# A change to a kernel

A Trainium2 kernel in raw Bass. Each change is traced through the code before it is run; then its result is given, and at the end why.

## The inputs

The reference program's inputs, by name, type and shape:

~~~text
x: float32 [64, 64, 256]
cond_1024: float32 [64, 256]
L0_cond_Wx: float32 [256, 1024]
L0_cond_Wh: float32 [256, 1024]
L0_cond_b: float32 [1024]
L0_ffn_w_gate: float32 [768, 256]
L0_ffn_w_up: float32 [768, 256]
L0_ffn_w_down: float32 [256, 768]
L1_cond_Wx: float32 [256, 256]
L1_cond_Wh: float32 [256, 256]
L1_cond_b: float32 [256]
L1_ffn_router_w: float32 [256, 8]
L1_ffn_router_b: float32 [8]
L1_ffn_sw1: float32 [256, 512]
L1_ffn_sb1: float32 [512]
L1_ffn_sw2: float32 [512, 256]
L1_ffn_sb2: float32 [256]
L1_ffn_rw1: float32 [8, 256, 512]
L1_ffn_rb1: float32 [8, 512]
L1_ffn_rw2: float32 [8, 512, 256]
L1_ffn_rb2: float32 [8, 256]
~~~

## The kernel

This version passes the check below. Parts that the changes do not touch are left out, as marked.

~~~python
from contextlib import ExitStack
import concourse.bass as bass
from concourse import mybir
ALU = mybir.AluOpType
ACT = mybir.ActivationFunctionType
AX = mybir.AxisListType
F32 = mybir.dt.float32
F16 = mybir.dt.float16
I16 = mybir.dt.int16
U16 = mybir.dt.uint16
I32 = mybir.dt.int32
U32 = mybir.dt.uint32
ds = bass.ds
P = 128
N = 64
T = 64
D = 256
KD = D // P
SC = KD * N
TILES = T // 2
GATES = 4 * D
I0 = 768
IT = I0 // P
H1 = 512
HT = H1 // P
E = 8
SLOTS = E + 1
SUPERS = 8
SUPER_T = T // SUPERS
CH = 4
PAIRS = TILES // 2
NEXT = ((0, 1), (2, 3), (4,), (5,))
BLOCK = 1024
BLOCKS = CH * IT
WBLK = 32
PIECES = 3 * I0 // P
QMAX = 32767.0
TINY = 1e-12
WS = 256.0
BIAS_SLOTS0 = GATES // P
BIAS_SLOTS1 = D // P
GATE_ORDER = [2, 3, 0, 1, 6, 7, 4, 5]
XRING = 4
STEPS = 2 * XRING
EARLY_FILLS = 2
X_CHUNKS = (0, 2, 6, 12, 20, TILES)
REGION = T * N
TOP_K = 2
HALVES = 2
UROWS = HALVES * P
UNITS = T * N * TOP_K // UROWS + E - 1
DUMMY = E - 1
ROW = 2 * D + 2 * (SLOTS + 1)
W_AT = D
DST_AT = D + SLOTS
RING = 4
TURNS = -(-UNITS // RING)
LAST = UNITS - RING * (TURNS - 1)
NOWHERE = 1.0e6
K_DST, K_LANE, K_BASE, K_UNIT = 0, TILES, TILES + HALVES, TILES + HALVES + E
K_TRASH = K_UNIT + UNITS
K_COLS = K_TRASH + RING * HALVES
def mixed_layers(nc, a, rows_dram, out):
    with ExitStack() as ctx:
        def sb(name, shape, dt):
            return ctx.enter_context(nc.sbuf_tensor(name, shape, dt))
        def sem(name):
            return ctx.enter_context(nc.semaphore(name))
        ps = ctx.enter_context(nc.psum_tensor("ps", [P, 8, 512], F32))
# ... lines 70 to 82 left out
        tmp = sb("tmp", [P, 4096], F32)
# ... lines 84 to 108 left out
        before = sb("before", [P, E, E], F32)
# ... lines 110 to 117 left out
        w9x = sb("w9x", [P, 4, 3 * SLOTS], F16)
        cond_n = tmp[0:N, 0:D]
        sel0 = tmp[0:2 * BIAS_SLOTS0, 256:768].bitcast(F16)
        braw0 = tmp[0:2 * BIAS_SLOTS0, 768:896]
        bhi0 = tmp[0:2 * BIAS_SLOTS0, 896:960].bitcast(F16)
        brow0 = tmp[0:2 * BIAS_SLOTS0, 960:1024].bitcast(F16)
        w9t = tmp[0:3 * SLOTS, 3072:3328].bitcast(F16)
        cmp_a = tmp[:, 3584:3840].rearrange("p (t e j) -> p t e j", e=E, j=E)
        cmp_b = tmp[:, 3840:4096].rearrange("p (t e j) -> p t e j", e=E, j=E)
        hr = cstate[:, SC:2 * SC]
        b2_hi = cstate[0:3 * SLOTS, 0:D // 2].bitcast(F16)
        def part(start, cols):
            return big[:, start:start + cols]
# ... lines 131 to 136 left out
        wh_raw = part(10752, 2048)
        rx_raw = part(12800, 512)
        rh_raw = part(13312, 512)
        gc = part(13824, 4 * SC)
        og = part(14336, SC)
        cell = gc[:, 3 * SC:4 * SC]
        igfc = cstate[:, :]
        tc = part(14592, SC)
        hb = part(14720, 2 * SC).bitcast(F16).rearrange("p (s h c) -> p s h c", s=2, h=2)
        wd = part(15488, 512)
        w16 = part(16000, 256).bitcast(I16)
        hs = part(16384, T * SC)
        tmp_i = tmp[:, :].bitcast(I16)
        tmp_u = tmp[:, :].bitcast(U16)
        qb = [tmp_i[:, i * BLOCK:(i + 1) * BLOCK] for i in range(2)]
        sq = [tmp_u[:, (2 + i) * BLOCK:(3 + i) * BLOCK] for i in range(2)]
        x2h = [tmp[:, 2048 + 512 * i:2304 + 512 * i].bitcast(F16) for i in range(4)]
        x2l = [tmp[:, 2304 + 512 * i:2560 + 512 * i].bitcast(F16) for i in range(4)]
        xs = tmp[:, 1024:2048].bitcast(F16).rearrange("p (s h d) -> p s h d", s=XRING, h=2)
        xt = tmp[:, 2048:3072].bitcast(F16).rearrange("p (s h k c) -> p s h k c", s=XRING, h=2, k=KD)
        stage = tmp[:, 0:2048].rearrange("p (m c) -> p m c", m=2)
        hf = [tmp[:, 2048 + 512 * i:2560 + 512 * i] for i in range(2)]
        EXP = 4096
        H1_AT = SLOTS * EXP
        def h1(part_, ht):
            at = H1_AT + part_ * 2048 + ht * 512
            return big16[:, at:at + 512]
        rows = wt_h[:, :, :].rearrange("p q c -> p (q c)")[:, 0:4 * ROW].rearrange("p (t c) -> p t c", c=ROW)
        empty = wt_l[:, :, :].rearrange("p q c -> p (q c)")[:, 0:ROW]
        rows32 = wt_h[:, :, :].rearrange("p q c -> p (q c)")[:, 0:4 * ROW].bitcast(F32).rearrange(
            "p (t c) -> p t c", c=ROW // 2)
        empty32 = empty.bitcast(F32)
        spare = wt_l[:, :, :].rearrange("p q c -> p (q c)").bitcast(F32)[:, 512:]
        count = spare[:, 0:6 * E].rearrange("p (i e) -> p i e", e=E)
        place = spare[:, 48:48 + 4 * E].rearrange("p (t e) -> p t e", e=E)
        place_j = spare[:, 80:80 + 4 * TOP_K * E].rearrange("p (t j e) -> p t j e", j=TOP_K, e=E)
        tiles_i = spare[:, 144:144 + E].bitcast(I32)
# ... lines 174 to 181 left out
        XT = 2 * KD * UROWS
        xrt = [xl[:, u * XT:(u + 1) * XT] for u in range(RING)]
        H = HT * UROWS
        h1r = [xl[:, RING * XT + 2 * u * H:RING * XT + 2 * (u + 1) * H] for u in range(2)]
        hfr = [tmp[:, 2048 + u * H:2048 + (u + 1) * H] for u in range(2)]
        yr = [tmp[:, u * HALVES * D:(u + 1) * HALVES * D] for u in range(RING)]
        reached = tmp[:, 3328:3328 + UNITS * E].rearrange("p (i e) -> p i e", e=E)
        d_cond, d_wx, d_wh, d_b, d_ffn, d_rnn, d_moe_small, d_base = (
            sem(s) for s in ("d_cond", "d_wx", "d_wh", "d_b", "d_ffn", "d_rnn", "d_moe_small", "d_base"))
        d_stage = [sem("d_stage1"), sem("d_stage2")]
        d_x = [sem(f"d_x{i}") for i in range(len(X_CHUNKS) - 1)]
        const_step = sem("const_step")
        cond_t = sem("cond_t")
        prep_v = sem("prep_v")
        h_hi = sem("h_hi")
        h_lo = sem("h_lo")
        w0_hi = sem("w0_hi")
        f_done, ig_done, o_done = sem("f_done"), sem("ig_done"), sem("o_done")
        f_tanh, ig_tanh, o_tanh, c_tanh = sem("f_tanh"), sem("ig_tanh"), sem("o_tanh"), sem("c_tanh")
        fc_done, ig_prod, c_done, hs_done, hmax_done = (
            sem(s) for s in ("fc_done", "ig_prod", "c_done", "hs_done", "hmax_done"))
        x_split, x_used = sem("x_split"), sem("x_used")
        x_turned = [sem(f"x_turned{i}") for i in range(XRING)]
        wq_step = sem("wq_step")
        w_tr, wt_hi_done, wt_lo_done = sem("w_tr"), sem("wt_hi_done"), sem("wt_lo_done")
        m_col, m_row, m_top, m_all, m_step = (sem(s) for s in ("m_col", "m_row", "m_top", "m_all", "m_step"))
        xq_int, xq_hi, xq_lo = sem("xq_int"), sem("xq_hi"), sem("xq_lo")
        pair_done, pair_free_v, pair_free_a = sem("pair_done"), sem("pair_free_v"), sem("pair_free_a")
        gate_max = sem("gate_max")
        gate_q, gate_t, gate_s, gated, gated_max = (
            sem(s) for s in ("gate_q", "gate_t", "gate_s", "gated", "gated_max"))
        up_q, gated_q, prod, prod_max = sem("up_q"), sem("gated_q"), sem("prod"), sem("prod_max")
        o_int, o_hi, o_lo = sem("o_int"), sem("o_hi"), sem("o_lo")
        down, x2_new, x2_hi, x2_lo, x2_tr, x2_out = (
            sem(s) for s in ("down", "x2_new", "x2_hi", "x2_lo", "x2_tr", "x2_out"))
        e_hi, e_lo = sem("e_hi"), sem("e_lo")
        b1_tr, b1_ready = sem("b1_tr"), sem("b1_ready")
        r_sum, r_tanh, r_hi, r_lo = sem("r_sum"), sem("r_tanh"), sem("r_hi"), sem("r_lo")
        d_const, empty_made, d_rows = sem("d_const"), sem("empty_made"), sem("d_rows")
        d_fill = [sem(f"d_fill{e}") for e in range(E)]
        placed_sum, row_ps, row_copied, row_tail, row_idx, filled = (
# ... lines 223 to 233 left out
        CONSTS = 9
        PREP_X = 17
        PREP0 = 21
        PREP1 = PREP0 + 6
        ROUTE_STEPS = 19
        TABLE_STEPS = 16 + HALVES
# ... lines 240 to 242 left out
        def col(c):
            return sc[:, c:c + 1]
        def w0_parts():
            for hi, lo, raw, scale in ((wx_h, wx_l, wx_raw, WS), (wh_h, wh_l, wh_raw, WS / 2)):
                hv, lv, rv = (v.rearrange("p (k c) -> p k c", k=KD) for v in (hi, lo, raw))
                for c0, c1, f in ((0, 3 * D, 0.5), (3 * D, 4 * D, 1.0)):
                    yield hv[:, :, c0:c1], lv[:, :, c0:c1], rv[:, :, c0:c1], scale * f
# ... lines 250 to 253 left out
        def _(sp):
            sp.dma_start(cond_n[:, :], a["cond_1024"]).then_inc(d_cond, 16)
            def load_x(i):
                j0, j1 = X_CHUNKS[i:i + 2]
                for tt in range(2):
                    sp.dma_start(xn[tt * N:(tt + 1) * N, j0:j1, :],
                                 x_dram.rearrange("n (j tt) d -> tt n j d", tt=2)[tt, :, j0:j1, :]).then_inc(d_x[i], 16)
            load_x(0)
            for dst, name, done in ((wx_raw, "L0_cond_Wx", d_wx), (wh_raw, "L0_cond_Wh", d_wh)):
                sp.dma_start(dst.rearrange("p (k c) -> p k c", k=KD),
                             a[name].rearrange("(k p) c -> p k c", p=P)).then_inc(done, 16)
            def turn_x(j):
                sp.wait_ge(x_split, 2 * j + 2)
                if j >= XRING:
                    sp.wait_ge(x_used, j - XRING + 1)
                sp.dma_start_transpose(xt[:, j % XRING, :, :, :].rearrange("p h k c -> p (h k) c"),
                                       xs[:, j % XRING, :, :].rearrange("p h d -> p (h d)")
                                       ).then_inc(x_turned[j % XRING], 16)
            load_x(1)
            for j in range(2):
# ... lines 274 to 307 left out
            def store_base(s):
                sp.wait_ge(added, 2 * s + 3)
                for tt in range(2):
                    sp.dma_start(out_rows[tt, :, 4 * s:4 * s + 4, :],
                                 xn[tt * N:(tt + 1) * N, 4 * s:4 * s + 4, :]).then_inc(d_base, 16)
# ... lines 313 to 327 left out
            def load(i, u):
                tile = sp.value_load(unit_i[0:1, 1, ds(i, 1)], min_val=0, max_val=E * REGION // UROWS + DUMMY - 1)
                sp.dma_start_transpose(xrt[u].bitcast(I16).rearrange("p (q r) -> p q r", r=UROWS),
                                       rows_dram.rearrange("(a r) c -> a r c", r=UROWS)[
                                           ds(tile, 1), :, 0:2 * D].rearrange("a r c -> (a r) c")).then_inc(u_turned[u], 16)
                sp.dma_start(xr[u][:, :, 2 * D:ROW].bitcast(I16),
                             rows_dram.rearrange("(a h p) c -> p a h c", h=HALVES, p=P)[
                                 :, ds(tile, 1), :, 2 * D:ROW].rearrange("p a h c -> p (a h) c")).then_inc(u_load[u], 16)
            def refill(g, u):
                sp.wait_ge(u_dst, RING * g + u - RING + 1)
                load(RING * g + u, u)
# ... lines 339 to 350 left out
        def _(pool):
            n = 0
            def step(ins):
                nonlocal n
                n += 1
                ins.then_inc(const_step, 1)
                pool.wait_ge(const_step, n)
# ... lines 358 to 363 left out
            def split_x(j):
                if j >= XRING:
                    pool.wait_ge(x_turned[j % XRING], 16 * (j // XRING))
                pool.tensor_copy(xs[:, j % XRING, 0, :], xn[:, j, :]).then_inc(x_split, 1)
                pool.wait_ge(x_split, 2 * j + 1)
                pool.tensor_tensor(xs[:, j % XRING, 1, :], xn[:, j, :], xs[:, j % XRING, 0, :],
                                   ALU.subtract).then_inc(x_split, 1)
# ... lines 371 to 390 left out
            pool.dma_start(rows_dram.rearrange("(a p) c -> p a c", p=P)[:, E * REGION // P:, :],
                           empty.bitcast(I16).unsqueeze(1).broadcast_to([P, DUMMY * HALVES, ROW])).then_inc(d_rows, 16)
            def to_rows(src, index, done):
                pool.indirect_dma_start(rows_dram[:, :], bass.IndirectOffsetOnAxis(index, 0), src, None,
                                        bounds_check=E * REGION - 1, oob_is_err=False).then_inc(done, 16)
            def superchunk_rows(s, between=None):
                pool.wait_ge(row_idx, s + 1)
                pool.wait_ge(row_tail, 2 * s + 2)
                pool.wait_ge(row_copied, 2 + 2 * s + 2)
                pool.sem_inc(rows_go, 1)
                for tt in range(4):
                    for j in range(TOP_K):
                        to_rows(rows[:, tt, :].bitcast(I16), row_j[:, tt, j:j + 1], d_rows)
                    if tt == 2 and between is not None:
                        pool.wait_ge(filled, HALVES)
                        fill(between)
            def fill(e):
                for h in range(HALVES):
                    to_rows(empty.bitcast(I16), fill_i[:, h * E + e:h * E + e + 1], d_fill[e])
# ... lines 410 to 414 left out
            def results(g, count):
                for u in range(count):
# ... lines 417 to 420 left out
                    for s in range(RING):
                        pool.wait_ge(u_out[s], (first + (RING - 1 - s)) // RING * (16 * HALVES) + OUT0)
                    pool.sem_inc(result_go, 1)
                    for h in range(HALVES):
                        at = HALVES * u + h
# ... lines 426 to 431 left out
                               empty32[:, 0:D].unsqueeze(1).broadcast_to([P, HALVES, D])).then_inc(u_out[u], OUT0)
            pool.wait_ge(table, TABLE_STEPS)
            pool.wait_ge(d_base, 16 * 2 * SUPERS)
            with pool.Fori(0, TURNS - 1) as g:
                results(g, RING)
            results(TURNS - 1, LAST)
            for u in range(RING):
                pool.wait_ge(u_out[u], OUT0 + 16 * HALVES * (TURNS if u < LAST else TURNS - 1))
        @block.tensor
        def _(pe):
            pe.wait_ge(const_step, 3)
            pe.wait_ge(d_cond, 16)
            for k in range(KD):
                mm = pe.transpose(ps[:, 6, k * N:(k + 1) * N], cond_n[:, k * P:(k + 1) * P], ident[0:N, 0:N])
            mm.then_inc(cond_t, 1)
            def gate_ps(par, s):
                bank, at = (0, s) if s < 2 else (2, s - 2) if s < 6 else (4, s - 6)
                return ps[:, bank + par, at * P:(at + 1) * P]
            def x_part(slot, par, half):
                for bank, s0, s1 in (((0, 0, 2), (2, 2, 6)) if half == 0 else ((4, 6, 8),)):
                    pe.matmul(ps[:, bank + par, 0:(s1 - s0) * P], brow0, sel0[:, s0 * P:s1 * P], start=True, stop=False,
                              skip_group_check=True)
                for s in range(4 * half, 4 * half + 4):
                    g = GATE_ORDER[s]
                    for k in range(KD):
                        cols = slice(k * GATES + g * P, k * GATES + (g + 1) * P)
                        for w, h in ((wx_h, 0), (wx_l, 0), (wx_h, 1)):
                            mm = pe.matmul(gate_ps(par, s), w[:, cols], xt[:, slot, h, k, :], start=False, stop=False,
                                           skip_group_check=True)
                if half:
                    mm.then_inc(x_used, 1)
            def h_part(t, u, par):
                def products(pairs, low):
                    for s, k in pairs:
                        g = GATE_ORDER[s]
                        cols = slice(k * GATES + g * P, k * GATES + (g + 1) * P)
                        for w in ((wh_h,) if low else (wh_h, wh_l)):
                            mm = pe.matmul(gate_ps(par, s)[:, u * N:(u + 1) * N], w[:, cols], hb[:, u, low, k * N:(k + 1) * N],
                                           start=False, stop=low == 1, skip_group_check=True)
                    return mm
                f, ig, o = ([(s, k) for s in slots for k in range(KD)] for slots in (range(2), range(2, 6), range(6, 8)))
                pe.wait_ge(h_hi, t + 1)
                products(f, 0)
                products(ig[:6], 0)
                pe.wait_ge(h_lo, t + 1)
                products(f, 1).then_inc(f_done, 1)
                products(ig[6:], 0)
                products(ig, 1).then_inc(ig_done, 1)
                products(o, 0)
                products(o, 1).then_inc(o_done, 1)
            def lstm_turn(i, pieces, last):
                for r in range(STEPS):
                    q, u = r // 2, r % 2
                    h_part(STEPS * i + r, u, q % 2)
                    if not (last and q == XRING - 1):
                        n = (q + 1) % XRING
                        if u == 0:
                            pe.wait_ge(x_turned[n], 16 * i + 16 * (1 + (q + 1) // XRING))
                        x_part(n, n % 2, u)
                    if r % 4 == 3 and r // 4 < len(pieces):
                        pe.wait_ge(wq_step, 5 * pieces[r // 4] + 5)
                        for c in range(4):
                            mm = pe.transpose(ps[:, 6, c * P:(c + 1) * P], wd[:, c * P:(c + 1) * P], ident[:, :])
                        mm.then_inc(w_tr, 1)
            pe.wait_ge(prep_v, PREP_X)
            pe.wait_ge(x_turned[0], 16)
            x_part(0, 0, 0)
            x_part(0, 0, 1)
            pe.wait_ge(prep_v, PREP0)
            with pe.Fori(0, 2) as i:
                lstm_turn(i, (), False)
            with pe.Fori(2, 6) as i:
                lstm_turn(i, (2 * i - 4, 2 * i - 3), False)
            lstm_turn(6, (8,), False)
            lstm_turn(7, (), True)
            def spread(n):
                pe.wait_ge(m_col, n + 1)
                pe.transpose(ps[0:1, 7, 0:P], colmax[:, n:n + 1], ident[:, :]).then_inc(m_row, 1)
                pe.wait_ge(m_top, n + 1)
                pe.matmul(ps[:, 7, 256 + n:257 + n], ones_row[:, :], top[:, n:n + 1],
                          start=True, stop=True).then_inc(m_all, 1)
            def ffn_pass(first_piece, free, before_=None, maxima=(), chunk_ready=None):
                def chunk(cc, first):
                    if chunk_ready is not None:
                        pe.wait_ge(chunk_ready, 2 * cc + 2)
                    for it in range(IT):
                        pe.wait_ge(free[0], free[1] + 1 + IT * cc + it)
                        if first and it < 3 and before_ is not None:
                            pe.wait_ge(before_, BLOCKS + 1 + it)
                        piece = first_piece + it
                        for half in range(2):
                            o = ps[:, 2 * (it % 3) + half, :]
                            r = [v[:, :, ds(16 * cc + 8 * half, 8), :] for v in (xh_v, xl_v)]
                            n = 0
                            for k in range(KD):
# ... lines 527 to 530 left out
                        mm.then_inc(pair_done, 1)
                        if first and it == 2:
                            for m in maxima:
                                spread(m)
# ... lines 535 to 543 left out
            def down_products(cc, j, it):
                pieces = slice(2 * IT + it // 2, 2 * IT + it // 2 + I0 // D + 1, I0 // D)
                cols = slice((it % 2) * P, (it % 2 + 1) * P)
                for h in range(2):
                    for w, x in ((wt_h, 0), (wt_l, 0), (wt_h, 1)):
                        at = (IT * cc + it) * 2 * BLOCK + x * BLOCK + (2 * j + h) * P
                        mm = pe.matmul(ps[:, j, h * D:(h + 1) * D], big16[:, ds(at, P)], w[:, pieces, cols],
                                       start=it == 0 and h == 0 and w is wt_h and x == 0,
                                       stop=it == IT - 1 and x == 1, skip_group_check=True)
                return mm
            def x2_transpose(n, j, first):
                pe.wait_ge(x2_lo, n + 1)
                if not (first and j < 2):
                    pe.wait_ge(x2_out, n - 1)
                for part_, v in enumerate((x2h[j], x2l[j])):
                    for k in range(KD):
                        for h in range(2):
                            at = part_ * 512 + k * 2 * P + h * P
                            mm = pe.transpose(ps[:, 4 + j % 2, :].bitcast(F16)[:, at:at + P],
                                              v[:, h * D + k * P:h * D + (k + 1) * P], ident16[:, :])
                mm.then_inc(x2_tr, 1)
            def down_turn(cc, first):
                for j in range(4):
                    n = 4 * cc + j
                    pe.wait_ge(x2_new, n - 3)
                    for it in range(IT):
                        if j == 0:
                            pe.wait_ge(o_lo, IT * cc + it + 1)
                        mm = down_products(cc, j, it)
                    mm.then_inc(down, 1)
                    x2_transpose(n - 4, j, first)
# ... lines 575 to 588 left out
            def rnn_step(t, first=False):
                if not first:
                    pe.wait_ge(r_hi, t)
                pe.matmul(ps[:, 6, 0:SC], brow1[:, :], sel1[:, :], start=True, stop=False, skip_group_check=True)
                def products(wh, wl, hi, lo, last):
                    for low in (0, 1):
                        for o in range(KD):
                            for k in range(KD):
                                cols = slice(k * D + o * P, k * D + (o + 1) * P)
                                for w in ((wh,) if low else (wh, wl)):
                                    mm = pe.matmul(ps[:, 6, o * N:(o + 1) * N], w[:, cols], (lo if low else hi)(k),
                                                   start=False, stop=last and low == 1, skip_group_check=True)
                    return mm
                def at(v, when):
                    return lambda k: v[:, ds(k * T * N + when * N, N)]
# ... lines 604 to 619 left out
            def superchunk(c, with_rnn):
                def rnn(r):
                    if with_rnn:
                        rnn_step(SUPER_T * c + SUPER_T + r)
                def tokens(v, tt, k):
                    return v[:, ds(k * T * N + (SUPER_T * c + 2 * tt) * N, P)]
                def router():
                    for tt in range(4):
                        n = 0
                        for k in range(KD):
                            for w, v in ((wr_h, xh), (wr_l, xh), (wr_h, xl)):
                                yield pe.matmul(ps[:, 7, tt * E:(tt + 1) * E], tokens(v, tt, k),
                                                w[:, k * E:(k + 1) * E], start=n == 0 and tt == 0, stop=n == 5,
                                                skip_group_check=True)
                                n += 1
# ... lines 635 to 637 left out
                for ht in range(HT):
# ... lines 639 to 650 left out
                    if ht == 0:
                        last.then_inc(route, 1)
                    mm.then_inc(up1, 1)
                    rnn(ht)
# ... lines 655 to 673 left out
                def down(tt):
                    n = 0
                    for ht in range(HT):
                        for hp, wp in ((0, 0), (0, 1), (1, 0)):
                            at = E * EXP + 2048 + wp * 1024 + ht * D
                            pe.matmul(ps[:, 4 + tt // 2, (tt % 2) * D:(tt % 2 + 1) * D],
                                      h1(hp, ht)[:, tt * P:(tt + 1) * P], big16[:, at:at + D],
                                      start=n == 0 and tt % 2 == 0, stop=False, skip_group_check=True)
                            n += 1
                def second_biases(b):
                    for tt in (2 * b, 2 * b + 1):
                        mm = pe.matmul(ps[:, 4 + b, (tt % 2) * D:(tt % 2 + 1) * D], w9t[:, tt * P:(tt + 1) * P],
                                       b2_x[:, :], start=False, stop=True, skip_group_check=True)
                    mm.then_inc(down1, 1)
# ... lines 688 to 719 left out
            def expert(i):
                return pe.value_load(unit_i[0:1, 0, ds(i, 1)], min_val=0, max_val=E)
            def unit_up(i, g, u, e):
                pe.wait_ge(u_turned[u], 16 * g + 16)
                for ht in range(HT):
# ... lines 725 to 727 left out
                    for k in range(KD):
                        for low, x in ((0, 0), (1, 0), (0, 1)):
                            at = (x * KD + k) * UROWS
                            mm = pe.matmul(ps[:, 2 * (u % 2) + ht // 2, (ht % 2) * UROWS:(ht % 2 + 1) * UROWS],
                                           big16[:, ds(e * EXP + low * 1024 + k * H1 + ht * P, P)],
                                           xrt[u][:, at:at + UROWS], start=n == 0 and ht % 2 == 0, stop=n == 5,
                                           skip_group_check=True)
                            n += 1
                    if ht % 2:
                        mm.then_inc(u_up, 1)
            def unit_down(i, u, e):
                pe.wait_ge(u_lo, 2 * i + 2)
                if not (isinstance(i, int) and i < 2):
                    pe.wait_ge(u_y, i - 1)
                n = 0
                for ht in range(HT):
                    for hp, wp in ((0, 0), (0, 1), (1, 0)):
                        for h in range(HALVES):
                            at = hp * H + ht * UROWS + h * P
                            mm = pe.matmul(ps[:, 6 + u % 2, h * D:(h + 1) * D], h1r[u % 2][:, at:at + P],
                                           big16[:, ds(e * EXP + 2048 + wp * 1024 + ht * D, D)],
                                           start=n == 0, stop=n >= 11 * HALVES, skip_group_check=True)
                            n += 1
                mm.then_inc(u_down, 1)
            unit_up(0, 0, 0, expert(0))
            def units(g, last):
                now = expert(RING * g)
                count = LAST if last else RING
                for u in range(count):
                    i = RING * g + u
                    if not (last and u + 1 >= count):
                        then = expert(i + 1)
                        unit_up(i + 1, g + (u + 1) // RING, (u + 1) % RING, then)
                    unit_down(i, u, now)
                    now = then
# ... lines 763 to 767 left out
        def _(act):
            b0 = a["L0_cond_b"].rearrange("(g c) -> g c", c=P)
            b1 = a["L1_cond_b"].rearrange("(g c) -> g c", c=P)
            for half in range(2):
                at = half * BIAS_SLOTS0
                act.dma_start(braw0[at:at + 2, :], b0[2:4, :]).then_inc(d_b, 16)
                act.dma_start(braw0[at + 2:at + 4, :], b0[0:2, :]).then_inc(d_b, 16)
                act.dma_start(braw0[at + 4:at + 6, :], b0[6:8, :]).then_inc(d_b, 16)
                act.dma_start(braw0[at + 6:at + 8, :], b0[4:6, :]).then_inc(d_b, 16)
                at = half * BIAS_SLOTS1
                act.dma_start(braw1[at:at + BIAS_SLOTS1, :], b1).then_inc(d_b, 16)
            act.sem_inc(pair_free_a, 3)
            act.sem_inc(gelu, 4)
            act.sem_inc(row_copied, 2)
            def of_step(bank, par, u, cols):
                return ps[:, bank + par, 0:cols].rearrange("p (g u n) -> p g u n", u=2, n=N)[:, :, u, :]
            def lstm_step(t, u, par):
                act.wait_ge(f_done, t + 1)
                act.activation(gc[:, 0:SC].rearrange("p (g n) -> p g n", n=N), of_step(0, par, u, 2 * P), ACT.Tanh,
                               scale=1 / WS).then_inc(f_tanh, 1)
                act.wait_ge(ig_done, t + 1)
                act.activation(gc[:, SC:3 * SC].rearrange("p (g n) -> p g n", n=N), of_step(2, par, u, 4 * P), ACT.Tanh,
                               scale=1 / WS).then_inc(ig_tanh, 1)
                act.wait_ge(o_done, t + 1)
                act.activation(og.rearrange("p (g n) -> p g n", n=N), of_step(4, par, u, 2 * P), ACT.Tanh,
                               scale=1 / WS).then_inc(o_tanh, 1)
                act.wait_ge(c_done, t + 1)
                act.activation(tc, cell, ACT.Tanh, scale=0.5).then_inc(c_tanh, 1)
            def lstm_turn(i, pieces):
                for r in range(STEPS):
                    lstm_step(STEPS * i + r, r % 2, r // 2 % 2)
                    if r % 4 == 3 and r // 4 < len(pieces):
                        w = pieces[r // 4]
                        act.wait_ge(w_tr, w + 1)
                        act.activation(wt_h[:, ds(2 * w, 2), :], ps[:, 6, :].rearrange("p (q c) -> p q c", q=2), ACT.Copy,
                                       scale=WS).then_inc(wt_hi_done, 1)
            act.wait_ge(d_wx, 16)
            for i, (hi, lo, raw, scale) in enumerate(w0_parts()):
                if i == 2:
                    act.wait_ge(d_wh, 16)
                act.activation(hi, raw, ACT.Copy, scale=scale).then_inc(w0_hi, 1)
            with act.Fori(0, 2) as i:
                lstm_turn(i, ())
            with act.Fori(2, 6) as i:
                lstm_turn(i, (2 * i - 4, 2 * i - 3))
            lstm_turn(6, (8,))
            lstm_turn(7, ())
            act.wait_ge(m_step, 2)
            for c in range(8):
                if c >= 2:
                    act.wait_ge(xq_lo, c - 1)
                act.activation(qb[c % 2], hs[:, c * BLOCK:(c + 1) * BLOCK], ACT.Copy, scale=col(C_IH)).then_inc(xq_int, 1)
            def pair(it):
                return ps[:, 2 * (it % 3):2 * (it % 3) + 2, :].rearrange("p b c -> p (b c)")
            def blk(p):
                return big[:, ds(p * BLOCK, BLOCK)]
            act.wait_ge(m_step, 4)
            act.wait_ge(xq_lo, 8)
            act.wait_ge(prep_v, PREP1)
            with act.Fori(0, CH) as cc:
                for it in range(IT):
                    act.wait_ge(pair_done, IT * cc + it + 1)
                    act.activation(blk(IT * cc + it), pair(it), ACT.Copy, scale=col(C_U)).then_inc(pair_free_a, 1)
            act.wait_ge(m_step, 9)
            act.wait_ge(pair_free_a, 3 + BLOCKS)
            with act.Fori(0, CH) as cc:
                for it in range(IT):
                    p = IT * cc + it
                    act.wait_ge(gated, p + 1)
                    act.activation(qb[it % 2], blk(p), ACT.Copy, scale=col(C_IG)).then_inc(gate_q, 1)
                    act.wait_ge(m_step, 8)
                    act.wait_ge(gate_q, p + 1)
                    act.activation(blk(p), qb[it % 2], ACT.Tanh, scale=col(C_SGH)).then_inc(gate_t, 1)
                    act.wait_ge(m_step, 8)
                    act.wait_ge(gate_t, p + 1)
                    act.activation(sq[it % 2], blk(p), ACT.Copy, bias=32768.0, scale=32768.0).then_inc(gate_s, 1)
            act.wait_ge(m_step, 18)
            with act.Fori(0, CH) as cc:
                for it in range(IT):
                    p = IT * cc + it
                    act.wait_ge(pair_done, 2 * BLOCKS + p + 1)
                    act.wait_ge(prod, p + 1)
                    act.activation(qb[it % 2], pair(it), ACT.Copy, scale=col(C_FU)).then_inc(pair_free_a, 1)
                    act.activation(tmp_i[:, (2 + it % 2) * BLOCK:(3 + it % 2) * BLOCK], blk(p), ACT.Copy,
                                   scale=col(C_F2)).then_inc(gated_q, 1)
            act.wait_ge(m_step, 23)
            def o_integers(p, it, first):
                if not first:
                    act.wait_ge(o_lo, p - 1)
                act.activation(qb[it % 2], blk(p), ACT.Copy, scale=col(C_F3)).then_inc(o_int, 1)
            def x2_high(n, j, first):
                act.wait_ge(x2_new, n + 1)
                if not first:
                    act.wait_ge(x2_tr, n - 3)
                act.activation(x2h[j], xn[:, ds(2 * n, 2), :].rearrange("p t c -> p (t c)"), ACT.Copy).then_inc(x2_hi, 1)
            def x2_transposed(n, j):
                act.wait_ge(x2_tr, n + 1)
                for part_, v in enumerate((xh, xl)):
                    ins = act.activation(v[:, :].rearrange("p (k c) -> p k c", k=KD)[:, :, ds(2 * n * P, 2 * P)],
                                         ps[:, 4 + j % 2, :].bitcast(F16)[:, part_ * 512:(part_ + 1) * 512].rearrange(
                                             "p (k c) -> p k c", k=KD), ACT.Copy)
                ins.then_inc(x2_out, 1)
            def down_turn(cc, first, last):
                for j in range(4):
                    n = 4 * cc + j
                    x2_high(n, j, first)
                    if not last:
                        for it in NEXT[j]:
                            o_integers(IT * cc + IT + it, it, False)
                    if not first:
                        x2_transposed(n - 4, j)
# ... lines 879 to 884 left out
            act.wait_ge(b1_tr, 1)
            act.activation(b1_t[:, :], ps[:, 7, 0:SLOTS * HT], ACT.Copy).then_inc(b1_ready, 1)
            act.wait_ge(b1_ready, 1)
            def rnn_tanh(t):
                act.wait_ge(r_sum, t + 1)
                act.activation(hr[:, :], ps[:, 6, 0:SC], ACT.Tanh, scale=1 / WS).then_inc(r_tanh, 1)
            def expert_high(q, e, m):
                act.wait_ge(d_stage[m], 16 * q + 16)
                act.activation(big16[:, ds(e * EXP + m * 2048, 1024)], stage[:, m, :], ACT.Copy,
                               scale=WS).then_inc(e_hi, 1)
# ... lines 895 to 901 left out
            def superchunk(c, with_rnn):
                def rnn(r):
                    if with_rnn:
                        rnn_tanh(SUPER_T * c + SUPER_T + r)
                def exponentials():
                    act.wait_ge(route_z, c + 1)
                    act.activation(ee[:, :, :], zz[:, :, :], ACT.Exp).then_inc(route_e, 1)
                def rows_out(b):
                    act.wait_ge(row_ps, 2 * c + b + 1)
                    act.wait_ge(d_rows, 16 + 128 * c)
                    act.activation(rows[:, 2 * b:2 * b + 2, 0:2 * D],
                                   ps[:, b, :].bitcast(F16).rearrange("p (t c) -> p t c", t=2),
                                   ACT.Copy).then_inc(row_copied, 1)
                if not with_rnn:
                    exponentials()
# ... lines 917 to 947 left out
            def unit_gelu(i, u):
                e = act.value_load(unit_i[0:1, 0, ds(i, 1)], min_val=0, max_val=E)
                for b in range(2):
                    act.wait_ge(u_up, 2 * i + b + 1)
                    if not (isinstance(i, int) and i < 2):
                        act.wait_ge(u_lo, 2 * i - 3 + b)
                    for ht in (2 * b, 2 * b + 1):
                        ins = act.activation(hfr[u % 2][:, ht * UROWS:(ht + 1) * UROWS],
                                             ps[:, 2 * (u % 2) + b, (ht % 2) * UROWS:(ht % 2 + 1) * UROWS], ACT.Gelu,
                                             scale=1 / WS, bias=b1_t[:, ds(HT * e + ht, 1)])
                    ins.then_inc(u_gelu, 1)
            unit_gelu(0, 0)
            def units(g, last):
                count = LAST if last else RING
                for u in range(count):
                    i = RING * g + u
                    if not (last and u + 1 >= count):
                        unit_gelu(i + 1, (u + 1) % RING)
# ... lines 966 to 970 left out
        def _(dve):
# ... lines 972 to 978 left out
            def prep(ins):
                nonlocal n_prep
                n_prep += 1
                ins.then_inc(prep_v, 1)
            def split(hi, lo, src, scale):
                prep(dve.tensor_scalar(hi, src, scale, None, ALU.mult))
                dve.wait_ge(prep_v, n_prep)
                prep(dve.scalar_tensor_tensor(out=lo, in0=src, scalar=scale, in1=hi, op0=ALU.mult, op1=ALU.subtract))
            prep(dve.memset(cell, 0.0))
            dve.wait_ge(const_step, 2)
            def selector(sel, neg, slots, width, scales):
                low, high = ident[0:2 * slots, 0:slots], ident[0:2 * slots, slots:2 * slots]
                v = sel[:, :].rearrange("q (s n) -> q s n", n=width)
                prep(dve.tensor_tensor(v, low.unsqueeze(2).broadcast_to([2 * slots, slots, width]),
                                       high.unsqueeze(2).broadcast_to([2 * slots, slots, width]), ALU.add))
                prep(dve.tensor_reduce(neg[:, :], high, AX.X, ALU.add))
                dve.wait_ge(prep_v, n_prep)
                prep(dve.tensor_scalar(neg[:, :], neg[:, :], -1.0, None, ALU.mult))
                for s0, s1, f in scales:
                    prep(dve.tensor_scalar(sel[:, s0 * width:s1 * width], sel[:, s0 * width:s1 * width], f, None, ALU.mult))
# ... lines 999 to 1007 left out
            def bias(bh, br, raw, neg):
                prep(dve.tensor_copy(bh[:, :], raw[:, :]))
                dve.wait_ge(prep_v, n_prep)
                prep(dve.scalar_tensor_tensor(out=br[:, :], in0=bh[:, :], scalar=neg[:, 0:1], in1=raw[:, :],
                                              op0=ALU.mult, op1=ALU.add))
# ... lines 1013 to 1021 left out
            assert n_prep == PREP0
            def lstm_step(t, u):
                dve.wait_ge(f_tanh, t + 1)
                dve.scalar_tensor_tensor(out=igfc[:, SC:2 * SC], in0=gc[:, 0:SC], scalar=1.0, in1=cell,
                                         op0=ALU.add, op1=ALU.mult).then_inc(fc_done, 1)
                dve.wait_ge(ig_tanh, t + 1)
                dve.scalar_tensor_tensor(out=igfc[:, 0:SC], in0=gc[:, SC:2 * SC], scalar=1.0, in1=gc[:, 2 * SC:3 * SC],
                                         op0=ALU.add, op1=ALU.mult).then_inc(ig_prod, 1)
                dve.wait_ge(fc_done, t + 1)
                dve.wait_ge(ig_prod, t + 1)
                dve.scalar_tensor_tensor(out=cell, in0=igfc[:, SC:2 * SC], scalar=0.5, in1=igfc[:, 0:SC],
                                         op0=ALU.mult, op1=ALU.add).then_inc(c_done, 1)
                dve.wait_ge(c_tanh, t + 1)
                dve.wait_ge(o_tanh, t + 1)
                hi, h = hb[:, 1 - u, 0, :], hs[:, ds(t * SC, SC)]
                dve.scalar_tensor_tensor(out=hi, in0=og, scalar=1.0, in1=tc,
                                         op0=ALU.add, op1=ALU.mult).then_inc(h_hi, 1)
                dve.scalar_tensor_tensor(out=h, in0=og, scalar=1.0, in1=tc,
                                         op0=ALU.add, op1=ALU.mult).then_inc(hs_done, 1)
                dve.wait_ge(hs_done, t + 1)
                dve.wait_ge(h_hi, t + 2)
                dve.tensor_tensor(hb[:, 1 - u, 1, :], h, hi, ALU.subtract).then_inc(h_lo, 1)
                dve.tensor_reduce(maxes[:, 0, ds(t, 1)], h, AX.X, ALU.max, apply_absolute_value=True).then_inc(hmax_done, 1)
            def lstm_turn(i, pieces):
                s16, i16 = blk_s[:, 0, :], blk_s[:, 1, :]
                for r in range(STEPS):
                    lstm_step(STEPS * i + r, r % 2)
                    if r // 4 >= len(pieces):
                        continue
                    w = pieces[r // 4]
                    raw = wn[:, ds(2 * w, 2), :].rearrange("p q (b c) -> p (q b) c", c=WBLK)
                    if r % 4 == 0:
                        dve.tensor_reduce(blk_s[:, 2, :], raw, AX.X, ALU.max,
                                          apply_absolute_value=True).then_inc(wq_step, 1)
                        dve.wait_ge(wq_step, 5 * w + 1)
                        dve.tensor_scalar(s16, blk_s[:, 2, :], 1 / 7.0, TINY, ALU.mult, ALU.max).then_inc(wq_step, 1)
                        dve.wait_ge(wq_step, 5 * w + 2)
                        dve.reciprocal(i16, s16).then_inc(wq_step, 1)
                    if r % 4 == 1:
                        dve.wait_ge(wq_step, 5 * w + 3)
                        dve.tensor_tensor(w16.rearrange("p (b c) -> p b c", c=WBLK), raw,
                                          i16.unsqueeze(2).broadcast_to([P, 16, WBLK]), ALU.mult).then_inc(wq_step, 1)
                    if r % 4 == 2:
                        dve.wait_ge(wq_step, 5 * w + 4)
                        dve.tensor_tensor(wd.rearrange("p (b c) -> p b c", c=WBLK),
                                          w16.rearrange("p (b c) -> p b c", c=WBLK),
                                          s16.unsqueeze(2).broadcast_to([P, 16, WBLK]), ALU.mult).then_inc(wq_step, 1)
                    if r % 4 == 3:
                        dve.wait_ge(wt_hi_done, w + 1)
                        dve.scalar_tensor_tensor(out=wt_l[:, ds(2 * w, 2), :],
                                                 in0=ps[:, 6, :].rearrange("p (q c) -> p q c", q=2), scalar=WS,
                                                 in1=wt_h[:, ds(2 * w, 2), :], op0=ALU.mult,
                                                 op1=ALU.subtract).then_inc(wt_lo_done, 1)
# ... lines 1075 to 1081 left out
            def greatest(n, row, cols):
                dve.tensor_reduce(colmax[:, n:n + 1], maxes[:, row, 0:cols], AX.X, ALU.max).then_inc(m_col, 1)
                dve.wait_ge(m_row, n + 1)
                dve.tensor_reduce(top[:, n:n + 1], ps[0:1, 7, 0:P], AX.X, ALU.max).then_inc(m_top, 1)
                dve.wait_ge(m_all, n + 1)
                return ps[:, 7, 256 + n:257 + n]
            n_step = 0
            def mstep(ins):
                nonlocal n_step
                n_step += 1
                ins.then_inc(m_step, 1)
                dve.wait_ge(m_step, n_step)
# ... lines 1094 to 1121 left out
            def pair(it):
                return ps[:, 2 * (it % 3):2 * (it % 3) + 2, :].rearrange("p b c -> p (b c)")
            def blk(p):
                return big[:, ds(p * BLOCK, BLOCK)]
            def abs_max(out_, in_):
                return dve.tensor_reduce(out_, in_, AX.X, ALU.max, apply_absolute_value=True)
# ... lines 1128 to 1179 left out
            def o_split(p, it):
                dve.wait_ge(o_int, p + 1)
                hi = big16[:, ds(p * 2 * BLOCK, BLOCK)]
                lo = big16[:, ds(p * 2 * BLOCK + BLOCK, BLOCK)]
                dve.tensor_copy(hi, qb[it % 2]).then_inc(o_hi, 1)
                dve.wait_ge(o_hi, p + 1)
                dve.tensor_tensor(lo, qb[it % 2], hi, ALU.subtract).then_inc(o_lo, 1)
            def down_turn(cc, first, last):
                for j in range(4):
                    n = 4 * cc + j
                    tiles = xn[:, ds(2 * n, 2), :].rearrange("p t c -> p (t c)")
                    dve.wait_ge(down, n + 1)
                    dve.scalar_tensor_tensor(out=tiles, in0=ps[:, j, :], scalar=col(C_OUT), in1=tiles,
                                             op0=ALU.mult, op1=ALU.add).then_inc(x2_new, 1)
                    dve.wait_ge(x2_hi, n + 1)
                    dve.tensor_tensor(x2l[j], tiles, x2h[j], ALU.subtract).then_inc(x2_lo, 1)
                    if not last:
                        for it in NEXT[j]:
                            o_split(IT * cc + IT + it, it)
# ... lines 1199 to 1204 left out
            def rnn_split(t):
                dve.wait_ge(r_tanh, t + 1)
                hi, lo = (v[:, :, ds(t, 1), :].rearrange("p k a n -> p k (a n)") for v in (xh_v, xl_v))
                new = hr[:, :].rearrange("p (k n) -> p k n", k=KD)
                dve.tensor_copy(hi, new).then_inc(r_hi, 1)
                dve.wait_ge(r_hi, t + 1)
                dve.tensor_tensor(lo, new, hi, ALU.subtract).then_inc(r_lo, 1)
            def expert_low(q, e, m):
                dve.wait_ge(e_hi, 2 * q + m + 1)
                at = e * EXP + m * 2048
                dve.scalar_tensor_tensor(out=big16[:, ds(at + 1024, 1024)], in0=stage[:, m, :], scalar=WS,
                                         in1=big16[:, ds(at, 1024)], op0=ALU.mult,
                                         op1=ALU.subtract).then_inc(e_lo, 1)
# ... lines 1218 to 1226 left out
            def over_e(v):
                return v.unsqueeze(2).broadcast_to([P, 4, E])
            def superchunk(c, with_rnn):
                k = 0
                def link(ins):
                    nonlocal k
                    k += 1
                    ins.then_inc(route_step, 1)
                    dve.wait_ge(route_step, ROUTE_STEPS * c + k)
                def rnn(r):
                    if with_rnn:
                        rnn_split(SUPER_T * c + SUPER_T + r)
                def hidden(ht):
                    dve.wait_ge(gelu, 4 + 4 * c + ht + 1)
                    dve.tensor_tensor(h1(1, ht), hf[ht % 2], h1(0, ht), ALU.subtract).then_inc(split_lo, 1)
# ... lines 1242 to 1313 left out
                def add_shared(b):
                    dve.wait_ge(down1, 2 * c + b + 1)
                    tiles = xn[:, ds(4 * c + 2 * b, 2), :].rearrange("p t c -> p (t c)")
                    dve.scalar_tensor_tensor(out=tiles, in0=ps[:, 4 + b, :], scalar=1 / WS, in1=tiles,
                                             op0=ALU.mult, op1=ALU.add).then_inc(added, 1)
# ... lines 1319 to 1329 left out
                def row(ins):
                    nonlocal k
                    k += 1
                    ins.then_inc(table, 1)
                    dve.wait_ge(table, k)
# ... lines 1335 to 1367 left out
            def unit_split(i, u):
                for b in range(2):
                    n = 2 * i + b
                    cols = slice(b * 2 * UROWS, (b + 1) * 2 * UROWS)
                    dve.wait_ge(u_gelu, n + 1)
                    if b == 0 and not (isinstance(i, int) and i < 2):
                        dve.wait_ge(u_down, i - 1)
                    hi, lo = h1r[u % 2][:, 0:H][:, cols], h1r[u % 2][:, H:2 * H][:, cols]
                    dve.tensor_copy(hi, hfr[u % 2][:, cols]).then_inc(u_hi, 1)
                    dve.wait_ge(u_hi, n + 1)
                    dve.tensor_tensor(lo, hfr[u % 2][:, cols], hi, ALU.subtract).then_inc(u_lo, 1)
# ... lines 1379 to 1391 left out
            unit_split(0, 0)
            def units(g, last):
                count = LAST if last else RING
                for u in range(count):
                    i = RING * g + u
                    if not (last and u + 1 >= count):
                        unit_split(i + 1, (u + 1) % RING)
                    unit_result(i, g, u)
# ... lines 1400 to 1403 left out
_INS = ['x', 'cond_1024', 'L0_cond_Wx', 'L0_cond_Wh', 'L0_cond_b', 'L0_ffn_w_gate', 'L0_ffn_w_up', 'L0_ffn_w_down',
        'L1_cond_Wx', 'L1_cond_Wh', 'L1_cond_b', 'L1_ffn_router_w', 'L1_ffn_router_b', 'L1_ffn_sw1', 'L1_ffn_sb1',
        'L1_ffn_sw2', 'L1_ffn_sb2', 'L1_ffn_rw1', 'L1_ffn_rb1', 'L1_ffn_rw2', 'L1_ffn_rb2']
def kernel(**inputs):
# ... lines 1408 to 1413 left out
    for name in _INS:
        v = _np.ascontiguousarray(inputs[name])
        arrays[f"in_{name}"] = v
        args[name] = nc.dram_tensor(f"in_{name}", v.shape, _mybir.dt.from_np(v.dtype), kind="ExternalInput").ap()
# ... lines 1418 to 1425 left out
    args["consts"] = nc.dram_tensor("consts", k.shape, F32, kind="ExternalInput").ap()
    rows = nc.dram_tensor("rows", (E * REGION + DUMMY * UROWS, ROW), I16, kind="Internal").ap()
    out = nc.dram_tensor("out_0", (T * N + RING * UROWS, D), F32, kind="ExternalOutput").ap()
# ... lines 1429 to 1432 left out
~~~

## The check

Each version is built for the chip and then run in the instruction-level simulator with its race detector on. The run must end, and the outputs must be finite and agree with the reference within bounds. A version can fail by a data race, a semaphore race, a deadlock, NaN or inf, wrong values, a read of memory that it has not written, or a refusal by the build. The simulator fills memory that was never written with NaN and refuses most reads of bytes that still belong to an earlier tile.

## Change 1, to the kernel above

~~~diff
--- before.py
+++ after.py
@@ -152,6 +152,7 @@
         sq = [tmp_u[:, (2 + i) * BLOCK:(3 + i) * BLOCK] for i in range(2)]
         x2h = [tmp[:, 2048 + 512 * i:2304 + 512 * i].bitcast(F16) for i in range(4)]
         x2l = [tmp[:, 2304 + 512 * i:2560 + 512 * i].bitcast(F16) for i in range(4)]
+        bias_rows = tmp[:, 3072:4096]
         xs = tmp[:, 1024:2048].bitcast(F16).rearrange("p (s h d) -> p s h d", s=XRING, h=2)
         xt = tmp[:, 2048:3072].bitcast(F16).rearrange("p (s h k c) -> p s h k c", s=XRING, h=2, k=KD)
         stage = tmp[:, 0:2048].rearrange("p (m c) -> p m c", m=2)
@@ -201,6 +202,8 @@
         fc_done, ig_prod, c_done, hs_done, hmax_done = (
             sem(s) for s in ("fc_done", "ig_prod", "c_done", "hs_done", "hmax_done"))
         x_split, x_used = sem("x_split"), sem("x_used")
+        bias_ps, bias_kept, fig_preset, o_preset = (
+            sem(s) for s in ("bias_ps", "bias_kept", "fig_preset", "o_preset"))
         x_turned = [sem(f"x_turned{i}") for i in range(XRING)]
         wq_step = sem("wq_step")
         w_tr, wt_hi_done, wt_lo_done = sem("w_tr"), sem("wt_hi_done"), sem("wt_lo_done")
@@ -447,10 +450,12 @@
             def gate_ps(par, s):
                 bank, at = (0, s) if s < 2 else (2, s - 2) if s < 6 else (4, s - 6)
                 return ps[:, bank + par, at * P:(at + 1) * P]
+            def biases(par):
+                for bank, s0, s1 in ((0, 0, 2), (2, 2, 6), (4, 6, 8)):
+                    mm = pe.matmul(ps[:, bank + par, 0:(s1 - s0) * P], brow0, sel0[:, s0 * P:s1 * P], start=True, stop=False,
+                                   skip_group_check=True)
+                mm.then_inc(bias_ps, 1)
             def x_part(slot, par, half):
-                for bank, s0, s1 in (((0, 0, 2), (2, 2, 6)) if half == 0 else ((4, 6, 8),)):
-                    pe.matmul(ps[:, bank + par, 0:(s1 - s0) * P], brow0, sel0[:, s0 * P:s1 * P], start=True, stop=False,
-                              skip_group_check=True)
                 for s in range(4 * half, 4 * half + 4):
                     g = GATE_ORDER[s]
                     for k in range(KD):
@@ -487,6 +492,7 @@
                         n = (q + 1) % XRING
                         if u == 0:
                             pe.wait_ge(x_turned[n], 16 * i + 16 * (1 + (q + 1) // XRING))
+                        pe.wait_ge(o_preset if u else fig_preset, XRING * i + q + 1)
                         x_part(n, n % 2, u)
                     if r % 4 == 3 and r // 4 < len(pieces):
                         pe.wait_ge(wq_step, 5 * pieces[r // 4] + 5)
@@ -494,6 +500,8 @@
                             mm = pe.transpose(ps[:, 6, c * P:(c + 1) * P], wd[:, c * P:(c + 1) * P], ident[:, :])
                         mm.then_inc(w_tr, 1)
             pe.wait_ge(prep_v, PREP_X)
+            biases(1)
+            biases(0)
             pe.wait_ge(x_turned[0], 16)
             x_part(0, 0, 0)
             x_part(0, 0, 1)
@@ -793,9 +801,17 @@
                                scale=1 / WS).then_inc(o_tanh, 1)
                 act.wait_ge(c_done, t + 1)
                 act.activation(tc, cell, ACT.Tanh, scale=0.5).then_inc(c_tanh, 1)
-            def lstm_turn(i, pieces):
+            def preset(par, bank, s0, s1, done):
+                act.activation(ps[:, bank + par, 0:(s1 - s0) * P], bias_rows[:, s0 * P:s1 * P], ACT.Copy).then_inc(done, 1)
+            def lstm_turn(i, pieces, last=False):
                 for r in range(STEPS):
-                    lstm_step(STEPS * i + r, r % 2, r // 2 % 2)
+                    q = r // 2
+                    lstm_step(STEPS * i + r, r % 2, q % 2)
+                    if r % 2 == 0 and not (last and q == XRING - 1):
+                        preset((q + 1) % 2, 4, 6, 8, o_preset)
+                    if r % 2 == 1 and not (last and q >= XRING - 2):
+                        act.activation(ps[:, q % 2, 0:2 * P], bias_rows[:, 0:2 * P], ACT.Copy)
+                        preset(q % 2, 2, 2, 6, fig_preset)
                     if r % 4 == 3 and r // 4 < len(pieces):
                         w = pieces[r // 4]
                         act.wait_ge(w_tr, w + 1)
@@ -806,12 +822,17 @@
                 if i == 2:
                     act.wait_ge(d_wh, 16)
                 act.activation(hi, raw, ACT.Copy, scale=scale).then_inc(w0_hi, 1)
+            act.wait_ge(bias_ps, 1)
+            for bank, s0, s1 in ((0, 0, 2), (2, 2, 6), (4, 6, 8)):
+                act.activation(bias_rows[:, s0 * P:s1 * P], ps[:, bank + 1, 0:(s1 - s0) * P], ACT.Copy).then_inc(bias_kept, 1)
+            act.wait_ge(bias_kept, 3)
+            act.sem_inc(fig_preset, 1)
             with act.Fori(0, 2) as i:
                 lstm_turn(i, ())
             with act.Fori(2, 6) as i:
                 lstm_turn(i, (2 * i - 4, 2 * i - 3))
             lstm_turn(6, (8,))
-            lstm_turn(7, ())
+            lstm_turn(7, (), True)
             act.wait_ge(m_step, 2)
             for c in range(8):
                 if c >= 2:
~~~

### Trace

1. The diff, hunk by hunk.
- `bias_rows = tmp[:, 3072:4096]`: a new fp32 view, 1024 columns, inside `tmp`.
- Four new semaphores: `bias_ps`, `bias_kept`, `fig_preset`, `o_preset`.
- PE `biases(par)`: three `start=True` bias matmuls into banks 0, 2, 4 plus `par`. The same matmuls leave `x_part`.
- PE `lstm_turn`: a wait on `fig_preset` (u=0) or `o_preset` (u=1) before each `x_part`.
- PE prologue: `biases(1)`, `biases(0)` after `PREP_X`.
- ACT `preset` and `lstm_turn`: copies from `bias_rows` into PSUM.
- ACT prologue: banks 1, 3, 5 copied into `bias_rows`, then `sem_inc(fig_preset, 1)`. The last turn passes `True`.

2. Layout. Bank 0 slots 0..1 give columns 0:256 of `bias_rows`, bank 2 slots 2..5 give 256:768, bank 4 slots 6..7 give 768:1024. Save and restore use the same triples, so each gate gets its own bias. The bias does not depend on parity, so a copy from the odd banks serves both. Sources and destinations are 128 partitions of fp32, and ScalarE may write 4-byte elements to PSUM.

3. Does anything else live in `tmp[:, 3072:4096]` during the LSTM? `xs` is 1024:2048 and `xt` is 2048:3072. `cond_n`, `sel0`, `braw0`, `bhi0` and `brow0` all end by 1024. The overlapping views are `w9t` (3072:3328), `cmp_a`, `cmp_b`, `x2h[2..3]`, `x2l[2..3]`, `reached` and `hfr`. `x2h` and `x2l` belong to the down projection, which already overwrites the `w9t` bytes. `w9t` feeds `second_biases` after that, so an early build of it could not survive in the old kernel either. The others are router or unit scratch. No printed LSTM-phase access overlaps.

4. Are brow0 and sel0 ready for the moved matmuls? They come after `pe.wait_ge(prep_v, PREP_X)`, the wait that guarded them before. `x_turned[0]` concerned only `xt`, and it still precedes `x_part(0, 0, 0)`. PE reaches `biases` without needing anything ACT does after its `bias_ps` wait, since ACT issues all `w0_hi` work first. No cycle forms there.

5. Will products accumulate on a value written by ACT? The Trainium skill's PSUM page says ScalarE writes neither set nor clear `has_written`, and a matmul without `first_mm` adds where the bit is set. Its warning is that a nonzero seed is lost where a `first_mm` left the bit clear. Here `biases` uses `start=True` once per bank with M=128. That clears all four quadrants, then sets bits on exactly columns 0:256, 0:512 and 0:256. `x_part` and `h_part` all use `start=False` on those same columns. Later in the LSTM, starts or transposes touch bank 6 only, and `spread` uses bank 7 after it. The bits stay set for all 32 pairs. `stop=True` clears none, so the danger in that warning does not arise.

6. First trips. `biases(1)` raises `bias_ps` to 1; `biases(0)` raises it to 2 and writes banks 0, 2, 4. ACT waits for 1 and reads 1, 3, 5, so the banks are disjoint from the second call. `x_part(0,0,*)` finds its bias already in the even banks. At i=0, q=0, u=0 PE needs `fig_preset >= 1`: the `sem_inc` follows `act.wait_ge(bias_kept, 3)`, so all three reads have finished and banks 1 and 3 still hold bias. At u=1 PE needs `o_preset >= 1`. ACT rewrites bank 5 after step 0 and increments to 1. The `bias_kept` wait also orders the saving writes before the preset reads.

7. Counts. After the odd step of pair q in turn i, `fig_preset` is 1 + 4i + q + 1 = 4i+q+2. PE's next pair needs 4i+(q+1)+1, equal. After the even step of pair q, `o_preset` is 4i+q+1, exactly PE's need. At i=3, q=3: PE needs fig 16, and 1+12+3 = 16 arrived at q=2. The preset then went to parity 0, and `x_part(0, 0, 0)` uses parity 0. The o preset at q=3 goes to `(q+1)%2` = 0, raising the count to 16.

8. Last turn, i=7. PE waits fig 29, 30, 31. The entry count is 29, and presets at q=0 and q=1 give 30 and 31; ACT skips q>=2. PE waits o 29, 30, 31; entry is 28, and q=0,1,2 supply them. Neither side comes up short. The Fori boundaries at 2 and 6 do not disturb the formulas, since `i` continues.

9. Could the o preset meet PE or an earlier read? At even r of pair q it writes bank 4+(q+1)%2. PE last wrote that in pair q-1, whose `o_done` ACT waited for. Its own tanh read is complete because DVE waited `o_tanh` before raising `h_hi`, which the next products need. PE's h products are in parity q, and x half 0 is in banks 0 and 2 of the other parity. PE enters bank 4+(q+1)%2 only after `o_preset`. This pair is ordered both ways.

10. Could the fig preset collide? At odd r it writes banks q%2 and 2+q%2. ACT has passed `f_done`, `ig_done` and `c_done` for that step. `c_done` follows DVE's `fc_done` and `ig_prod`, hence both tanh reads. PE may then be in bank 4+q%2, the other parity, or bank 6. Its next entry to parity q's f/ig banks waits for `fig_preset`. A quadrant conflict would need the same bank, and none is shared.

11. The f copy carries no increment; the ig copy behind it does. ScalarE is described as strict FIFO, with semaphore updates firing on instruction completion. Both copies are ACT engine instructions, so the later completion covers the earlier. The sequencer-issued `sem_inc` sits before any engine increment of `fig_preset`, behind an explicit wait. Only it can meet the wait for 1.

12. Is there a circular wait within a step? PE at even r issues `h_part(t)` before x half 0, whose fig preset came after step t-1's `c_tanh`. At odd r it issues `h_part(t+1)` before waiting on the o preset from step t. ACT's presets need nothing from the blocked `x_part`. The `w_tr` wait comes after the odd preset, and PE's transposes follow x half 1, whose o preset was issued one step earlier. Progress continues.

13. After the LSTM, reuse of `bias_rows` and of banks 0..5 lies behind `m_step` and FFN chains. Every preset's completion was consumed by a PE wait before the final h products, whose results feed those chains. Parts of `ffn_pass` and `chunk` are not printed, but these printed waits already finish the presets.

14. Weighing. Counts, parities, bytes and written bits all agree. The riskiest new access is ACT's nonzero seed under `start=False` products; it is closed by the single `start=True` in `biases` covering exactly the reused columns. Remaining doubt is an unseen early use of `tmp` above 3072. The forecast is a pass.

Verdict before the run: it passes the check (chance of passing: 87 in 100).

### Result

The version passed the check.

## Why change 1 passed

A near version failed with a data race:

~~~text
PsumBankConflict: PSUM bank conflict (core 0): PE WRITE(ps) and the earlier Activation READ(ps) both use PSUM bank 1, partitions 0-31, and nothing orders them: the earlier instruction is Activation instruction #15 and engine PE is only synchronized with Activation instructions through #14.
Prior Instruction I-9061 : ACT Activation wait:S[bias_ps]>=1 out=[dt.float32@tmp_set+3072:[[4096, 128], [1, 256]]] in=[dt.float32@ps_set+512:[[4096, 128], [1, 256]], 0, 1, 0] func=ActivationFunctionType.Copy  update:S[bias_kept]++1
[cut]
~~~

From that version to this one:

~~~diff
--- before.py
+++ after.py
@@ -823,9 +823,9 @@
                     act.wait_ge(d_wh, 16)
                 act.activation(hi, raw, ACT.Copy, scale=scale).then_inc(w0_hi, 1)
-            act.sem_inc(fig_preset, 1)
             act.wait_ge(bias_ps, 1)
             for bank, s0, s1 in ((0, 0, 2), (2, 2, 6), (4, 6, 8)):
                 act.activation(bias_rows[:, s0 * P:s1 * P], ps[:, bank + 1, 0:(s1 - s0) * P], ACT.Copy).then_inc(bias_kept, 1)
             act.wait_ge(bias_kept, 3)
+            act.sem_inc(fig_preset, 1)
             with act.Fori(0, 2) as i:
                 lstm_turn(i, ())
~~~

The riskiest place is the first odd-parity pair. ACT saves the biases by reading banks 1, 3 and 5. PE must not start accumulating `x_part(1, 1, 0)` in banks 1 and 3 before those reads end. PE's only new guard there is `pe.wait_ge(o_preset if u else fig_preset, XRING * i + q + 1)`, which asks for `fig_preset` 1 at i=0, q=0. The code meets that value with `act.sem_inc(fig_preset, 1)`, placed after `act.wait_ge(bias_kept, 3)`, so all three reads are complete first.

In the near version the increment stood before the save copies. The wait for 1 could then pass with no read done. Its message names the bank 1 read into `tmp_set+3072`, which is the first save copy, as Activation #15, with PE synchronized only through #14. The PE write is likely that first `x_part`; the message does not name it.

The rule that two engines may not use one bank and quadrant unordered comes from the PSUM skill page and the message. The nonzero seed is kept by one `start=True` matmul per bank in `biases`, over exactly the columns later preset: the page says ScalarE writes leave the written bits alone.

On a chip. No chip run of this version is shown, and a pass in the simulator leaves that open.

The trace in hindsight. The forecast was right. Step 6 decided it: the increment follows `bias_kept` 3, the line the near version had misplaced. Steps 5, 7 and 8 recount correctly: `fig_preset` ends at 31, `o_preset` at 31.

Step 10 has a harmless false phrase, "PE may then be in bank 4+q%2". ACT has by then passed `act.wait_ge(o_done, t + 1)`, and PE returns to that bank only after the next pair's `o_preset`. No conflict follows either way.

Step 13 touches unprinted parts of `ffn_pass` and `chunk` but rests on printed waits. The result settles, for the simulator, step 14's doubt about an unseen early use of `tmp` above column 3072.

To carry over. When a bias matmul is replaced by a saved copy restored into PSUM, check that the credit releasing the first accumulation comes after the completed save reads of that bank. Check too that earlier matmuls set the written bits on every restored column and quadrant, and that no later start or transpose in that bank cleared them.
